# A change to a kernel

A Trainium2 kernel in raw Bass. Each change is traced through the code before it is run; then its result is given, and at the end why.

## The inputs

From the reference program:

~~~python
kernel_name = 'mk_gnn_resnorm_d1_gnn_r8_75daa1'
_drawn_inputs = setup_inputs
def setup_inputs(seed: int=0):
    np.random.seed(seed)
    _w = jnp.asarray
    def _rec_inputs():
        import jax
        import jax.numpy as jnp
        _gk = jax.random.key(seed)
        x = -6.415e-05 + 1 * jax.random.normal(jax.random.fold_in(_gk, 1), (6250, 512), jnp.float32)
        src = jax.random.randint(jax.random.fold_in(_gk, 2), (100000,), 0, 6250, jnp.int32)
        dst = jax.random.randint(jax.random.fold_in(_gk, 3), (100000,), 0, 6250, jnp.int32)
        _o = jnp.argsort(dst, stable=True)
        src = src[_o]
        dst = dst[_o]
        return (x, src, dst)
    x, src, dst = _rec_inputs()
    def _L0_gnn_setup():
        import jax, jax.numpy as jnp
        import numpy as np
        N, E, DM, H, DFF = (2500, 80000, 512, 8, 256)
        DK = DM // H
        def _layernorm(x, g, b, eps=1e-05):
            mu = jnp.mean(x, axis=-1, keepdims=True)
            var = jnp.mean(jnp.square(x - mu), axis=-1, keepdims=True)
            return (x - mu) * jax.lax.rsqrt(var + eps) * g + b
        key = jax.random.key(seed)
        ks = jax.random.split(key, 12)
        s = 0.02
        h = jax.random.normal(ks[0], (N, DM), dtype=jnp.float32)
        src = jax.random.randint(ks[1], (E,), 0, N, dtype=jnp.int32)
        dst = jnp.sort(jax.random.randint(ks[2], (E,), 0, N, dtype=jnp.int32))
        return {'h': h, 'src': src, 'dst': dst, 'Wq': jax.random.normal(ks[3], (DM, DM), dtype=jnp.float32) * s, 'Wk': jax.random.normal(ks[4], (DM, DM), dtype=jnp.float32) * s, 'Wv': jax.random.normal(ks[5], (DM, DM), dtype=jnp.float32) * s, 'Wo': jax.random.normal(ks[6], (DM, DM), dtype=jnp.float32) * s, 'ln1_g': jnp.ones((DM,), jnp.float32), 'ln1_b': jnp.zeros((DM,), jnp.float32), 'ln2_g': jnp.ones((DM,), jnp.float32), 'ln2_b': jnp.zeros((DM,), jnp.float32), 'W1': jax.random.normal(ks[7], (DM, DFF), dtype=jnp.float32) * s, 'b1': jnp.zeros((DFF,), jnp.float32), 'W2': jax.random.normal(ks[8], (DFF, DM), dtype=jnp.float32) * s, 'b2': jnp.zeros((DM,), jnp.float32)}
    _L0_gnn_all = _L0_gnn_setup()
    _L0_gnn_in = {k: v for k, v in _L0_gnn_all.items() if k in ('Wq', 'Wk', 'Wv', 'Wo', 'ln1_g', 'ln1_b', 'ln2_g', 'ln2_b', 'W1', 'b1', 'W2', 'b2')}
    del _L0_gnn_all
    return {'x': x, 'src': src, 'dst': dst, 'L0_gnn_Wq': _L0_gnn_in['Wq'], 'L0_gnn_Wk': _L0_gnn_in['Wk'], 'L0_gnn_Wv': _L0_gnn_in['Wv'], 'L0_gnn_Wo': _L0_gnn_in['Wo'], 'L0_gnn_ln1_g': _L0_gnn_in['ln1_g'], 'L0_gnn_ln1_b': _L0_gnn_in['ln1_b'], 'L0_gnn_ln2_g': _L0_gnn_in['ln2_g'], 'L0_gnn_ln2_b': _L0_gnn_in['ln2_b'], 'L0_gnn_W1': _L0_gnn_in['W1'], 'L0_gnn_b1': _L0_gnn_in['b1'], 'L0_gnn_W2': _L0_gnn_in['W2'], 'L0_gnn_b2': _L0_gnn_in['b2']}
def setup_inputs(seed=0):
    import zlib
    import numpy as np
    out = dict(_drawn_inputs(seed))
    spreads = {'L0_gnn_ln1_g': (1.0, 0.2),
     'L0_gnn_ln1_b': (0.0, 0.1),
     'L0_gnn_ln2_g': (1.0, 0.2),
     'L0_gnn_ln2_b': (0.0, 0.1),
     'L0_gnn_b1': (0.0, 0.752),
     'L0_gnn_b2': (0.0, 0.1)}
    factors = {'L0_gnn_Wq': 8.0, 'L0_gnn_Wk': 8.0}
    for name, (base, spread) in spreads.items():
        noise = np.random.default_rng([zlib.crc32(name.encode()), seed]).standard_normal(out[name].shape)
        drawn = base * np.exp(spread * noise) if base else spread * noise
        out[name] = jnp.asarray(drawn.astype(out[name].dtype))
    for name, factor in factors.items():
        out[name] = (out[name] * factor).astype(out[name].dtype)
    return out
~~~

## The kernel

This version passes the check below. Parts that the changes do not touch are left out, as marked.

~~~python
import concourse.bass as bass
from concourse import mybir
from contextlib import ExitStack
P = 128
NODES, EDGES, D, HEADS, DFF = 6250, 100000, 512, 8, 256
DK = D // HEADS
KC = D // P
FC = DFF // P
BLOCKS = -(-NODES // P)
TILES = 784
STEPS = 832
UN = 16
RUNS = 16
RL = STEPS // RUNS
RE = RL * P
GROUPS = 7
TROWS = GROUPS * P
XT = 53
DZ = DK + 1
W = HEADS * DZ
RING = 8
SKIP = 20000
BIG = 2.0 ** 126
EPS = 1e-5
SUM_HEADS = 4
MUL_HEADS = 4
def program(nc, a, out):
    f32, bf16, i32 = mybir.dt.float32, mybir.dt.bfloat16, mybir.dt.int32
    ALU, ACT, AX = mybir.AluOpType, mybir.ActivationFunctionType, mybir.AxisListType
    ds = bass.ds
    ctx = ExitStack()
    def sb(name, shape, dt=f32):
        return ctx.enter_context(nc.sbuf_tensor(name, shape, dt))
    def sem(name):
        return ctx.enter_context(nc.semaphore(name))
    def wait(eng, s, n):
        if not isinstance(n, int) or n > 0:
            eng.wait_ge(s, n)
            if eng is nc.gpsimd and not isinstance(n, int):
                eng.nop(nofuse=True)
# ... lines 41 to 47 left out
    def dram(name, shape, dt):
        return nc.dram_tensor(name, shape, dt, kind="Internal").ap()
# ... lines 50 to 54 left out
    with ctx:
        R = sb("R", [P, BLOCKS * W])
        E = sb("E", [P, (RL + 1) * P])
        wq = sb("wq", [P, KC, D])
# ... lines 59 to 61 left out
        ring = sb("ring", [P, RING, W])
        prod = sb("prod", [P, 4, W])
        oh = sb("oh", [P, 2, 8, P])
        loc = sb("loc", [P, 2, 8 * P], bf16)
        xt = sb("xt", [P, 2, KC, P])
        vout = sb("vout", [P, W])
        src_t = sb("src_t", [P, TROWS], i32)
        loc_t = sb("loc_t", [P, TROWS], bf16)
        inv_t = sb("inv_t", [P, TROWS], bf16)
        blk1 = sb("blk1", [1, STEPS], i32)
        blk3 = sb("blk3", [1, STEPS], i32)
        idx = sb("idx", [P, 2, UN], i32)
        ident = sb("ident", [P, P])
        iota_row = sb("iota_row", [P, P], bf16)
        iota_col = sb("iota_col", [P, 1])
        one = sb("one", [1, 1])
        b1_col = sb("b1_col", [P, FC])
        g1_col = sb("g1_col", [P, KC])
        o1_col = sb("o1_col", [P, KC])
        eps = sb("eps", [P, 1])
        est = sb("est", [P, HEADS, UN])
        junk = sb("junk", [P, DK])
        q_blk = R[:, :].rearrange("p (b w) -> p b w", w=W)
        wk = ring[:, 0:KC, 0:D]
        e_all = E[:, 0:HEADS * STEPS].rearrange("p (h s) -> p h s", h=HEADS)
        s_wk = sem("wk_in")
        s_w, s_w2, s_pc = sem("wq_in"), sem("weights_in"), sem("pool_constants")
        s_x = [sem(f"xt_in{i}") for i in range(2)]
        s_qps, s_kps = sem("q_product_done"), sem("k_product_done")
        s_qout, s_kout = sem("q_copied"), sem("k_copied")
        s_kst = [sem(f"k_stored{i}") for i in range(2)]
        s_tin, s_const, s_tab = sem("table_inputs_in"), sem("constants_ready"), sem("tables_done")
        s_tidx, s_tg = sem("tile_index_ready"), sem("edge_rows_in")
        s_tT, s_tTc = sem("table_transposed"), sem("table_copied")
        s_rows, s_tst, s_tld = sem("table_rows_ready"), sem("table_rows_stored"), sem("block_rows_in")
        s_dc = sem("vector_chain")
        chain = [0]
        def link(dve, ins):
            chain[0] += 1
            ins.then_inc(s_dc, 1)
            dve.wait_ge(s_dc, chain[0])
        TB = 34 * W
        N3 = GROUPS * P
        def tmp(n, cols=N3):
            return R[:, TB + n * N3:TB + n * N3 + cols]
        last_i, lastf, key = (E[:, i * TILES:(i + 1) * TILES] for i in range(3))
        rows_i = tmp(0, 3 * N3).bitcast(i32).rearrange("p (g w) -> p g w", g=GROUPS)
        dstf = tmp(3).rearrange("p (g w) -> p g w", g=GROUPS)
        prevf = tmp(4).rearrange("p (g w) -> p g w", g=GROUPS)
# ... lines 111 to 114 left out
        scol, tstep, bstep, base = (small[:, i * 8:i * 8 + GROUPS] for i in range(4))
        scol_i, tstep_i, bstep_i = (small[:, 32 + i * 8:32 + i * 8 + GROUPS].bitcast(i32) for i in range(3))
        iota_t = E[:, 4 * TILES:5 * TILES]
        iota_ti = E[:, 5 * TILES:6 * TILES].bitcast(i32)
        iota_ri = E[:, 6 * TILES:6 * TILES + P].bitcast(i32)
        iota_ci = E[:, 6 * TILES + P:6 * TILES + P + 1].bitcast(i32)
        kout = prod[:, 0:2, 0:D]
        x_tile = lambda t: a["xt"][ds(t, 1)].rearrange("a p k n -> p (a k) n")
        s_idx = [sem(f"k_index_columns_in{i}") for i in range(2)]
        s_loc = [sem(f"loc_in{i}") for i in range(2)]
        s_xv = sem("xt_for_v_in")
        def load_loc(sp, n, half):
            sp.dma_start(loc[:, half], loc_d[ds(n * 8 * P, 8 * P)].rearrange("(a w) -> a w", a=1)
                         .to_broadcast([P, 8 * P])).then_inc(s_loc[half], 16)
        def load_idx(sp, group, par):
            sp.dma_start(idx[:, par, :], src_t[:, ds(group * UN, UN)]).then_inc(s_idx[par], 16)
        with nc.psum_tensor("ps_q", [P, 2, D], f32) as ps_q, \
                nc.psum_tensor("ps_k", [P, 2, D], f32) as ps_k, \
                nc.psum_tensor("ps_t", [P, 2, D], f32) as ps_t, nc.Block(no_gpsimd_drain=True) as block:
            @block.sync
            def _(sp):
                sp.dma_start(last_i.bitcast(i32), a["tile_last"][0:1, :].to_broadcast([P, TILES])).then_inc(s_tin, 16)
                sp.dma_start(wq[:], a["wq"]).then_inc(s_w, 16)
                def load(t, slot):
                    wait(sp, s_kps, t - 1)
                    sp.dma_start(xt[:, slot], x_tile(t)).then_inc(s_x[slot], 16)
                def store(t, slot):
                    wait(sp, s_kout, t + 1)
                    sp.dma_start(k_tab[ds(t * P, P), :], kout[:, slot]).then_inc(s_kst[slot], 16)
                def pair(i):
                    for slot in range(2):
                        t = 2 * i + slot
                        load(t, slot)
                        if isinstance(t, int) and t == 0:
                            sp.dma_start(wk, a["wk"]).then_inc(s_wk, 16)
                        if isinstance(t, int) and t == 1:
                            sp.dma_start(wv[:], a["wv"]).then_inc(s_w2, 16)
                            sp.dma_start(w1[:], a["w1"]).then_inc(s_w2, 16)
                            sp.dma_start(w2[:], a["w2"]).then_inc(s_w2, 16)
                        if not (isinstance(t, int) and t == 0):
                            store(t - 1, 1 - slot)
                pair(0)
                with sp.Fori(1, 8) as i:
                    pair(i)
                sp.wait_ge(s_rows, 1)
                for n, t in enumerate((seg_d, loc_d)):
                    sp.dma_start(t.rearrange("(g p w) -> p g w", p=P, w=P), packed[:, n]).then_inc(s_tst, 16)
                with nc.allow_non_contiguous_dma(reason="896 block numbers, once"):
                    sp.dma_start(blk_d.rearrange("(g p) -> p g", p=P), bstep_i).then_inc(s_tst, 16)
                    sp.wait_ge(s_tst, 48)
# ... lines 165 to 169 left out
                load(BLOCKS - 1, 0)
                sp.wait_ge(s_tTc, 2 * GROUPS)
                for par in range(2):
                    load_idx(sp, par, par)
                    load_loc(sp, par, par)
                sp.wait_ge(s_kps, BLOCKS - 1)
                sp.dma_start(xt[:, 1], x_tile(0)).then_inc(s_xv, 16)
                store(BLOCKS - 2, 1)
                store(BLOCKS - 1, 0)
                sp.wait_ge(s_w2, 48)
                sp.wait_ge(s_tld, 32)
                sp.wait_ge(s_kst[0], 16 * (BLOCKS // 2 + 1))
                sp.wait_ge(s_kst[1], 16 * (BLOCKS // 2))
            @block.tensor
            def _(pe):
                pe.wait_ge(s_w, 16)
                def tile(i, slot):
                    t = 2 * i + slot
                    wait(pe, s_x[slot], 16 * (i + 1))
                    wait(pe, s_qout, t - 1)
                    wait(pe, s_kout, t - 1)
                    for ps, w, done in ((ps_q, wq, s_qps), (ps_k, wk, s_kps)):
                        if isinstance(t, int) and t == 0 and w is wk:
                            pe.wait_ge(s_wk, 16)
                        for c in range(KC):
                            last = nc.tensor.matmul(ps[:, slot, :], xt[:, slot, c, :], w[:, c, :],
                                                    start=(c == 0), stop=(c == KC - 1))
                        last.then_inc(done, 1)
                def pair(i):
                    tile(i, 0)
                    tile(i, 1)
                pair(0)
                with pe.Fori(1, 8) as i:
                    pair(i)
                pe.wait_ge(s_const, 1)
                pe.wait_ge(s_rows, 1)
                for g in range(GROUPS):
                    for n, what in ((0, srcf), (1, dstf)):
                        wait(pe, s_tTc, 2 * g + n - 1)
                        nc.tensor.transpose(ps_t[:, n, 0:P], what[:, g, :], ident[:]).then_inc(s_tT, 1)
                with pe.Fori(8, BLOCKS // 2) as i:
                    pair(i)
                tile(BLOCKS // 2, 0)
            @block.scalar
            def _(act):
                def tile(i, slot):
                    t = 2 * i + slot
                    wait(act, s_qps, t + 1)
                    nc.scalar.activation(q_blk[:, ds(t, 1), 0:D].rearrange("p a w -> p (a w)"),
                                         ps_q[:, slot, :], ACT.Copy).then_inc(s_qout, 1)
                    wait(act, s_kps, t + 1)
                    wait(act, s_kst[slot], 16 * i)
                    nc.scalar.activation(kout[:, slot, :], ps_k[:, slot, :], ACT.Copy).then_inc(s_kout, 1)
                def pair(i):
                    tile(i, 0)
                    tile(i, 1)
                pair(0)
                with act.Fori(1, 12) as i:
                    pair(i)
                act.wait_ge(s_tTc, 2 * GROUPS)
                act.wait_ge(s_tst, 48)
                with act.Fori(12, BLOCKS // 2) as i:
                    pair(i)
                tile(BLOCKS // 2, 0)
            @block.gpsimd
            def _(pool):
                nc.gpsimd.memset(ident[:], 0.0).then_inc(s_pc, 1)
                nc.gpsimd.iota(iota_ti, [[1, TILES]], base=0, channel_multiplier=0).then_inc(s_pc, 1)
                nc.gpsimd.iota(scol_i, [[P, GROUPS]], base=0, channel_multiplier=1).then_inc(s_pc, 1)
                nc.gpsimd.iota(iota_ri, [[1, P]], base=0, channel_multiplier=0).then_inc(s_pc, 1)
                nc.gpsimd.iota(iota_ci, [[0, 1]], base=0, channel_multiplier=1).then_inc(s_pc, 1)
                nc.gpsimd.memset(one[:], 1.0).then_inc(s_pc, 1)
                nc.gpsimd.memset(ring[:, KC:RING, :], 0.0)
                nc.gpsimd.memset(ring[:, 0:KC, D:W], 0.0)
                nc.gpsimd.memset(vout[:], 1.0)
                nc.gpsimd.memset(eps[:], EPS)
                pool.wait_ge(s_pc, 1)
                nc.gpsimd.affine_select(out=ident[:], in_=ident[:], compare_op=ALU.not_equal, fill=1.0,
                                        base=0, pattern=[[-1, P]], channel_multiplier=1).then_inc(s_const, 1)
                pool.wait_ge(s_tidx, 1)
                for g in range(GROUPS):
                    pool.indirect_dma_start(out=rows_i[:, g, :], out_offset=None, in_=a["edges"],
                                            in_offset=bass.IndirectOffsetOnAxis(ap=tstep_i[:, g:g + 1], axis=0),
                                            bounds_check=TILES - 1, oob_is_err=False).then_inc(s_tg, 16)
                pool.wait_ge(s_tg, 16 * GROUPS)
            @block.vector
            def _(dve):
                v = nc.vector
                dve.wait_ge(s_tin, 16)
                dve.wait_ge(s_pc, 6)
                v.tensor_copy(iota_row[:], iota_ri)
                v.tensor_copy(iota_col[:], iota_ci)
# ... lines 262 to 300 left out
        with nc.psum_tensor("ps_qx", [P, 4, D], f32) as ps_qx, \
                nc.psum_tensor("ps_v", [P, D], f32) as ps_v, nc.Block(no_gpsimd_drain=True) as block:
            @block.sync
            def _(sp):
                def body(i):
                    for par in range(2):
                        g = 2 * i + par
                        for half in range(2):
                            n = 2 * g + 2 + half
                            wait(sp, s_oh, n - 1)
                            load_loc(sp, n, half)
                        wait(sp, s_vout, g + 1)
                        sp.dma_start(v_tab[ds(g * P, P), :], vout[:]).then_inc(s_vst, 16)
                        sp.dma_start(xt[:, 1], x_tile(g + 1)).then_inc(s_xv, 16)
                        if not (isinstance(g, int) and g >= RL - 2):
                            wait(sp, s_mul, UN * (g + 1))
                            load_idx(sp, g + 2, par)
                repeat(sp, RL // 2 - 1, body)
                body(RL // 2 - 1)
                sp.wait_ge(s_vst, 16 * RL)
                for half in range(2):
                    sp.wait_ge(s_loc[half], 16 * (RL + 1))
                sp.wait_ge(s_xv, 16 * (RL + 1))
            @block.gpsimd
            def _(pool):
                bound = pool.to_reg(BLOCKS * P - 1)
                def body(i):
                    for par in range(2):
                        wait(pool, s_idx[par], 16 * (i + 1))
                        for u in range(UN):
                            s = UN * (2 * i + par) + u
                            wait(pool, s_mul, s - 7)
                            pool.indirect_dma_start(out=ring[:, u % RING, 0:D], out_offset=None, in_=k_tab,
                                                    in_offset=bass.IndirectOffsetOnAxis(ap=idx[:, par, u:u + 1], axis=0),
                                                    bounds_check=bound, oob_is_err=False).then_inc(s_k[u % RING], 16)
                repeat(pool, RL // 2, body)
            @block.tensor
            def _(pe):
                regs = [pe.alloc_register(f"pe_blk{u}") for u in range(8)]
                def body(i):
                    for half in range(2):
                        blk = load8(pe, regs, blk1, UN * i + 8 * half)
                        wait(pe, s_oh, 2 * i + half + 1)
                        for u in range(8):
                            s = UN * i + 8 * half + u
                            wait(pe, s_mul, s - 3)
                            nc.tensor.matmul(ps_qx[:, u % 4, :], oh[:, half, u, :],
                                             q_blk[:, ds(blk[u], 1), 0:D].rearrange("p a w -> p (a w)"),
                                             start=True, stop=True).then_inc(s_qx, 1)
                            if half and u % 2:
                                c = u // 2
                                if c == 0:
                                    wait(pe, s_xv, 16 * (i + 1))
                                last = nc.tensor.matmul(ps_v[:], xt[:, 1, c, :], wv[:, c, :],
                                                        start=(c == 0), stop=(c == KC - 1))
                                if c == KC - 1:
                                    last.then_inc(s_vps, 1)
                repeat(pe, RL, body)
            @block.vector
            def _(dve):
                def build(n, half):
                    wait(dve, s_loc[half], 16 * ((n - half) // 2 + 1) if isinstance(n, int) else 8 * (n - half) + 16)
                    wait(dve, s_qx, 8 * (n - 1))
                    nc.vector.tensor_scalar(oh[:, half].rearrange("p u w -> p (u w)"), loc[:, half],
                                            iota_col[:, 0:1], None, ALU.is_equal).then_inc(s_oh, 1)
                build(0, 0)
                def body(i):
                    for u in range(UN):
                        s = UN * i + u
                        if u == 4:
                            build(2 * i + 1, 1)
                        if u == 12:
                            build(2 * i + 2, 0)
                        wait(dve, s_qx, s + 1)
                        wait(dve, s_k[u % 8], 32 * i + 16 * (u // 8 + 1))
                        wait(dve, s_sum, s - 3)
                        nc.vector.tensor_tensor(prod[:, u % 4, 0:D], ps_qx[:, u % 4, :], ring[:, u % 8, 0:D],
                                                ALU.mult).then_inc(s_mul, 1)
                        if not (isinstance(s, int) and s == 0):
                            sums(s - 1, (u - 1) % UN)
                        if u == 10:
                            move(2 * i, 0)
                        if u == 2 and not isinstance(i, int):
                            move(2 * i - 1, 1)
                def sums(s, u):
                    wait(dve, s_mul, s + 1)
                    nc.vector.tensor_reduce(est[:, 0:SUM_HEADS, u], prod[:, u % 4, 0:SUM_HEADS * DK]
                                            .rearrange("p (h d) -> p h d", h=SUM_HEADS), AX.X, ALU.add).then_inc(s_red, 1)
                def move(n, half):
                    wait(dve, s_red, 8 * n + 8)
                    wait(dve, s_sum, 8 * n + 8)
                    nc.vector.tensor_tensor(e_all[:, :, ds(8 * n, 8)], est[:, :, 8 * half:8 * half + 8],
                                            inv_t[:, ds(8 * n, 8)].unsqueeze(1).to_broadcast([P, HEADS, 8]),
                                            ALU.add).then_inc(s_mc, 1)
                repeat(dve, RL, body)
                sums(STEPS - 1, UN - 1)
                move(2 * RL - 1, 1)
            @block.scalar
            def _(act):
                def body(i):
                    for u in range(UN):
                        s = UN * i + u
                        wait(act, s_mul, s + 1)
                        wait(act, s_mc, 2 * i - 1 + u // 8)
                        for h in range(SUM_HEADS, HEADS):
                            part = prod[:, u % 4, h * DK:(h + 1) * DK]
                            ins = nc.scalar.activation(part, part, ACT.Copy,
                                                       accum_out=est[:, h, u:u + 1])
                        ins.then_inc(s_sum, 1)
                    wait(act, s_vps, i + 1)
                    wait(act, s_vst, 16 * i)
                    nc.scalar.activation(vout[:].rearrange("p (h d) -> p h d", h=HEADS)[:, :, 0:DK],
                                         ps_v[:].rearrange("p (h d) -> p h d", h=HEADS), ACT.Copy).then_inc(s_vout, 1)
                repeat(act, RL, body)
        s_mi = sem("masks_in")
        s_sc, s_eT, s_eM = sem("scores_staged"), sem("scores_transposed"), sem("scores_masked")
        s_col, s_colT, s_row, s_rowT = sem("ends_ready"), sem("ends_transposed"), sem("carries_ready"), sem("carries_transposed")
        s_wc, s_bp = sem("columns_in"), sem("folded_bias_product")
        s_max, s_any = sem("maxima_done"), sem("starts_summed")
        s_dead, s_zero, s_wo = sem("maxima_used"), sem("sums_cleared"), sem("late_weights_in")
        sc_t = R[:, 0:RE]
        mx_t = R[:, RE:2 * RE]
        seg_t = R[:, 2 * RE:2 * RE + RE // 2 + 2].bitcast(bf16)
        work_end = 2 * RE + RE // 2 + 2
        stage = prod[:, 0:2, 0:D]
        cols = est[:, 0, 0:8]
        rows = oh[0:1, 0, :, :]
        e_runs = e_all.rearrange("p h (j c) -> p c h j", c=RL)
        def units(eng, unit):
            def pair(i):
                unit(2 * i, 0)
                unit(2 * i + 1, 1)
            repeat(eng, RL // 8, pair)
            unit(RL // 4 - 1, 0)
        gains = [wv[:, c, :] for c in range(4)] + [vout[:, 0:D]]
        cut = 4352
        z1, z2 = 5400, 11600
        sc_any = E[:, 0:z2 - z1]
        s_v = [sem(f"v_rows_in{i}") for i in range(RING)]
        s_idx3 = [sem(f"v_index_columns_in{i}") for i in range(2)]
        s_order = sem("index_table_reordered")
        src_c = xt[:].rearrange("p a k n -> p (a k n)")[:, 0:STEPS].bitcast(i32)
        def load_idx3(sp, c, par):
            sp.dma_start(idx[:, par, :], src_c[:, ds(c * RUNS, RUNS)]).then_inc(s_idx3[par], 16)
        def gather(pool, i, par, j, bound):
            s = UN * (2 * i + par) + j
            if j == 0:
                wait(pool, s_idx3[par], 16 * (i + 1))
            wait(pool, s_wd, s - 7)
            wait(pool, s_wa, s - 7)
            pool.indirect_dma_start(out=ring[:, j % RING, :], out_offset=None, in_=v_tab,
                                    in_offset=bass.IndirectOffsetOnAxis(ap=idx[:, par, j:j + 1], axis=0),
                                    bounds_check=bound, oob_is_err=False).then_inc(s_v[j % RING], 16)
        s_wd, s_wa = sem("vector_heads_weighted"), sem("scalar_heads_weighted")
        with nc.psum_tensor("ps_e", [P, 2, D], f32) as ps_e, \
                nc.psum_tensor("ps_c", [P, 2, D], f32) as ps_c, \
                nc.psum_tensor("ps_b", [P, D], f32) as ps_b, nc.Block(no_gpsimd_drain=True) as block:
            @block.sync
            def _(sp):
                for h in range(HEADS):
                    at = slice(h * RUNS, (h + 1) * RUNS)
                    sp.dma_start(seg_t[at, 0:RE], seg_d[0:RUNS * RE].rearrange("(j w) -> j w", j=RUNS)).then_inc(s_mi, 16)
                    with nc.allow_non_contiguous_dma(reason="the first slot of the next run, 16 values"):
                        sp.dma_start(seg_t[at, RE:RE + 1], seg_d[RE:(RUNS + 1) * RE].rearrange("(j w) -> j w", j=RUNS)[:, 0:1]).then_inc(s_mi, 16)
                sp.wait_ge(s_order, 1)
                for par in range(2):
                    load_idx3(sp, par, par)
                sp.dma_start(wq[:], a["wo"]).then_inc(s_wo, 16)
                for name, to in zip(("ln1_g", "ln1_b", "ln2_g", "ln2_b", "b2"), gains):
                    sp.dma_start(to, a[name].to_broadcast([P, D])).then_inc(s_wo, 16)
                for name, to in (("b1", b1_col), ("g1_col", g1_col), ("o1_col", o1_col)):
                    sp.dma_start(to[:], a[name]).then_inc(s_wc, 16)
                sp.wait_ge(s_wc, 48)
                sp.wait_ge(s_mi, 16 * 2 * HEADS)
                sp.wait_ge(s_wo, 16 * 6)
            @block.scalar
            def _(act):
                def unit(n, slot):
                    wait(act, s_eT, n - 1)
                    nc.scalar.activation(stage[:, slot, :].rearrange("p (c h j) -> p c h j", c=4, h=HEADS),
                                         e_runs[:, ds(4 * n, 4), :, :], ACT.Copy).then_inc(s_sc, 1)
                units(act, unit)
                act.wait_ge(s_mi, 16 * 2 * HEADS)
                for way in range(2):
                    nc.scalar.activation(mx_t, seg_t[:, way:RE + way], ACT.Copy, scale=2.0 ** -20,
                                         accum_out=cols[:, 2 * way + 1:2 * way + 2]).then_inc(s_any, 1)
                    act.wait_ge(s_any, way + 1)
                act.wait_ge(s_bp, 1)
                for j in range(FC):
                    nc.scalar.activation(b1_col[:, j:j + 1], ps_b[:, j:j + 1], ACT.Identity, bias=b1_col[:, j:j + 1])
                for c in range(KC):
                    nc.scalar.activation(w1[:, c, :], w1[:, c, :], ACT.Copy, scale=g1_col[:, c:c + 1])
                act.wait_ge(s_dead, 2)
                nc.scalar.activation(R[:, z1:z2], sc_any, ACT.Copy, scale=0.0).then_inc(s_zero, 1)
            @block.tensor
            def _(pe):
                def unit(n, slot):
                    wait(pe, s_sc, n + 1)
                    wait(pe, s_eM, n - 1)
                    for c in range(4):
                        ins = nc.tensor.transpose(ps_e[:, slot, c * P:(c + 1) * P],
                                                  stage[:, slot, c * P:(c + 1) * P], ident[:])
                    ins.then_inc(s_eT, 1)
                units(pe, unit)
                pe.wait_ge(s_wc, 48)
                for j in range(FC):
                    for c in range(KC):
                        ins = nc.tensor.matmul(ps_b[:, j:j + 1], w1[:, c, j * P:(j + 1) * P], o1_col[:, c:c + 1],
                                               start=(c == 0), stop=(c == KC - 1))
                ins.then_inc(s_bp, 1)
                for way in range(2):
                    pe.wait_ge(s_col, way + 1)
                    for n in range(2):
                        ins = nc.tensor.transpose(ps_c[0:1, 0, n * P:(n + 1) * P], cols[:, 2 * way + n:2 * way + n + 1], ident[:])
                    ins.then_inc(s_colT, 1)
                    pe.wait_ge(s_row, way + 1)
                    nc.tensor.matmul(ps_c[:, 1, 0:1], rows[0:1, 4 * way + 3, :], one[0:1, 0:1],
                                     start=True, stop=True).then_inc(s_rowT, 1)
            @block.gpsimd
            def _(pool):
                nc.gpsimd.tensor_copy(src_c.rearrange("p (c j) -> p c j", j=RUNS),
                                      src_t[:, 0:STEPS].rearrange("p (j c) -> p c j", c=RL)).then_inc(s_order, 1)
                for j in range(RING):
                    gather(pool, 0, 0, j, BLOCKS * P - 1)
                nc.gpsimd.memset(R[:, work_end:BLOCKS * W], 0.0).then_inc(s_zero, 1)
                pool.wait_ge(s_wo, 16 * 6)
                nc.gpsimd.tensor_tensor(gains[1], gains[1], gains[4], ALU.add)
                pool.wait_ge(s_max, 1)
                nc.gpsimd.tensor_tensor(E[:, cut:RE], sc_t[:, cut:RE], mx_t[:, cut:RE], ALU.subtract).then_inc(s_dead, 1)
                pool.wait_ge(s_dead, 2)
                nc.gpsimd.memset(R[:, z2:work_end], 0.0).then_inc(s_zero, 1)
            @block.vector
            def _(dve):
                v = nc.vector
                def unit(n, slot):
                    wait(dve, s_eT, n + 1)
                    v.tensor_copy(sc_t[:, ds(4 * P * n, 4 * P)], ps_e[:, slot, :]).then_inc(s_eM, 1)
                units(dve, unit)
                dve.wait_ge(s_eM, RL // 4)
                dve.wait_ge(s_mi, 16 * 2 * HEADS)
                for way, (reset, data) in enumerate(((seg_t[:, 0:RE], sc_t),
                                                         (seg_t[:, RE:0:-1], mx_t[:, ::-1]))):
                    end = RE - 1 if way == 0 else 0
                    trial = E[:, 0:RE] if way == 0 else E[:, 0:RE][:, ::-1]
                    link(dve, v.tensor_tensor_scan(trial, reset, data, -BIG, ALU.add, ALU.max))
                    v.tensor_copy(cols[:, 2 * way:2 * way + 1], E[:, end:end + 1])
                    dve.wait_ge(s_any, 2)
                    v.tensor_scalar(cols[:, 2 * way + 1:2 * way + 2], cols[:, 2 * way + 1:2 * way + 2],
                                    0.0, -BIG, ALU.is_lt, ALU.mult).then_inc(s_col, 1)
                    dve.wait_ge(s_colT, way + 1)
                    got, res, inc, carry = (rows[0:1, 4 * way + n, :] for n in range(4))
                    heads = lambda r: r.rearrange("a (h j) -> a h j", h=HEADS)
                    v.tensor_copy(got, ps_c[0:1, 0, 0:P])
                    link(dve, v.tensor_copy(res, ps_c[0:1, 0, P:2 * P]))
                    first = 0 if way == 0 else RUNS - 1
                    v.memset(carry, -BIG)
                    link(dve, v.memset(heads(res)[:, :, first:first + 1], -BIG))
                    if way == 0:
                        link(dve, v.tensor_tensor_scan(inc, res, got, -BIG, ALU.add, ALU.max))
                        v.tensor_copy(heads(carry)[:, :, 1:RUNS], heads(inc)[:, :, 0:RUNS - 1]).then_inc(s_row, 1)
                    else:
                        link(dve, v.tensor_tensor_scan(inc[:, ::-1], res[:, ::-1], got[:, ::-1], -BIG, ALU.add, ALU.max))
                        v.tensor_copy(heads(carry)[:, :, 0:RUNS - 1], heads(inc)[:, :, 1:RUNS]).then_inc(s_row, 1)
                    dve.wait_ge(s_rowT, way + 1)
                    link(dve, v.tensor_copy(cols[:, 4 + way:5 + way], ps_c[:, 1, 0:1]))
                    link(dve, v.tensor_tensor_scan(mx_t if way == 0 else mx_t[:, ::-1], reset, data,
                                                   cols[:, 4 + way:5 + way], ALU.add, ALU.max))
                v.memset(E[:, RE:RE + P], 0.0).then_inc(s_max, 1)
                v.tensor_tensor(E[:, 0:cut], sc_t[:, 0:cut], mx_t[:, 0:cut], ALU.subtract).then_inc(s_dead, 1)
                dve.wait_ge(s_dead, 2)
                v.memset(R[:, 0:z1], 0.0).then_inc(s_zero, 1)
        s_oh3 = sem("v_onehot_ready")
        s_exp, s_exT, s_exc = sem("weights_ready"), sem("weights_transposed"), sem("weights_copied")
        s_pv, s_acc = sem("step_summed"), sem("step_added")
        loc_c = loc_t[:, 0:STEPS].rearrange("p (j c) -> p j c", c=RL)
        oht = oh[:, 1, :, :]
        exs = oh[:, 0, 4:6, :]
        exl = oh[:, 0, 6:8, :]
        with nc.psum_tensor("ps_a", [P, 2, 2, D], f32) as ps_a, \
                nc.psum_tensor("ps_ex", [P, 2, D], f32) as ps_ex, nc.Block(no_gpsimd_drain=True) as block:
            @block.sync
            def _(sp):
                def body(i):
                    for par in range(2):
                        c = 2 * i + par
                        wait(sp, s_wd, UN * (c + 1))
                        wait(sp, s_wa, UN * (c + 1))
                        load_idx3(sp, c + 2, par)
                repeat(sp, RL // 2 - 1, body)
            @block.gpsimd
            def _(pool):
                bound = pool.to_reg(BLOCKS * P - 1)
                def body(i):
                    for par in range(2):
                        for j in range(UN):
                            if not (isinstance(i, int) and par == 0 and j < RING):
                                gather(pool, i, par, j, bound)
                repeat(pool, RL // 2, body)
            @block.scalar
            def _(act):
                def weights(c, slot):
                    wait(act, s_exT, c - 1)
                    nc.scalar.activation(exs[:, slot, :], E[:, ds(c * P, P)], ACT.Exp, scale=DK ** -0.5).then_inc(s_exp, 1)
                def copies(c, slot):
                    wait(act, s_exT, c + 1)
                    wait(act, s_wa, UN * (c - 1))
                    nc.scalar.activation(exl[:, slot, :], ps_ex[:, slot, 0:P], ACT.Copy).then_inc(s_exc, 1)
                weights(0, 0)
                copies(0, 0)
                def body(i):
                    for par in range(2):
                        c = 2 * i + par
                        for j in range(UN):
                            s = UN * c + j
                            if j == 6:
                                weights(c + 1, 1 - par)
                            if j == 12:
                                copies(c + 1, 1 - par)
                            if j == 0:
                                wait(act, s_exc, c + 1)
                            wait(act, s_v[j % 8], 32 * c + 16 * (j // 8 + 1))
                            wait(act, s_pv, s - 3)
                            for h in range(MUL_HEADS, HEADS):
                                ins = nc.scalar.activation(prod[:, j % 4, h * DZ:(h + 1) * DZ],
                                                           ring[:, j % 8, h * DZ:(h + 1) * DZ], ACT.Copy,
                                                           scale=exl[:, par, h * RUNS + j:h * RUNS + j + 1])
                            ins.then_inc(s_wa, 1)
                repeat(act, RL // 2, body)
            @block.tensor
            def _(pe):
                def turn(c, slot):
                    wait(pe, s_exp, c + 1)
                    wait(pe, s_wd, UN * (c - 1))
                    wait(pe, s_exc, c - 1)
                    nc.tensor.transpose(ps_ex[:, slot, 0:P], exs[:, slot, :], ident[:]).then_inc(s_exT, 1)
                turn(0, 0)
                def body(i):
                    for par in range(2):
                        c = 2 * i + par
                        for j in range(UN):
                            s = UN * c + j
                            if j == 10:
                                turn(c + 1, 1 - par)
                            if j % 2 == 0:
                                wait(pe, s_oh3, 8 * c + j // 2 + 1)
                            wait(pe, s_wd, s + 1)
                            wait(pe, s_wa, s + 1)
                            wait(pe, s_acc, s - 1)
                            for n in range(2):
                                ins = nc.tensor.matmul(ps_a[:, j % 2, n, 0:W // 2], oht[:, j % 8, :],
                                                       prod[:, j % 4, n * W // 2:(n + 1) * W // 2], start=True, stop=True)
                            ins.then_inc(s_pv, 1)
                repeat(pe, RL // 2, body)
            @block.vector
            def _(dve):
                v = nc.vector
                regs = [dve.alloc_register(f"dve_blk{u}") for u in range(8)]
                dve.wait_ge(s_zero, 4)
                late = [dve.alloc_register(f"dve_late{u}") for u in range(4)]
                def add(s, n, blk):
                    to = q_blk[:, ds(blk, 1), :].rearrange("p a (n w) -> p (a n) w", n=2)
                    wait(dve, s_pv, s + 1)
                    wait(dve, s_acc, s)
                    v.tensor_tensor(to, to, ps_a[:, n % 2, :, 0:W // 2], ALU.add).then_inc(s_acc, 1)
                def last_two(s):
                    dve.load(late, blk3[0:1, ds(s - 4, 4)])
                    return [dve.snap(r, min_val=0, max_val=BLOCKS - 1) for r in late[2:]]
                def body(i):
                    before = None if isinstance(i, int) else last_two(2 * UN * i)
                    for par in range(2):
                        c = 2 * i + par
                        for j in range(UN):
                            s = UN * c + j
                            wait(dve, s_pv, s - 3)
                            wait(dve, s_exc, c + 1)
                            wait(dve, s_v[j % 8], 32 * c + 16 * (j // 8 + 1))
                            n = MUL_HEADS
                            v.tensor_tensor(prod[:, j % 4, 0:n * DZ].rearrange("p (h d) -> p h d", h=n),
                                            ring[:, j % 8, 0:n * DZ].rearrange("p (h d) -> p h d", h=n),
                                            ps_ex[:, par, 0:P].rearrange("p (h j) -> p h j", h=HEADS)[:, 0:n, j:j + 1]
                                            .to_broadcast([P, n, DZ]), ALU.mult).then_inc(s_wd, 1)
                            if j % 2 == 0:
                                v.tensor_tensor(oht[:, j % 8:j % 8 + 2, :], iota_row[:].unsqueeze(1).to_broadcast([P, 2, P]),
                                                loc_c[:, j:j + 2, ds(c, 1)].to_broadcast([P, 2, P]),
                                                ALU.is_equal).then_inc(s_oh3, 1)
                            n = UN * par + j - 2
                            if n >= 0:
                                if n % 8 == 0:
                                    blk = load8(dve, regs, blk3, 2 * UN * i + n)
                                add(s - 2, n, blk[n % 8])
                            elif before:
                                add(s - 2, n % 2, before[n + 2])
                repeat(dve, RL // 2, body)
                for n, blk in enumerate(last_two(STEPS)):
                    add(STEPS - 2 + n, n, blk)
        s_xa = [sem(f"x_for_residual1_in{i}") for i in range(2)]
        s_xb = [sem(f"x_for_residual2_in{i}") for i in range(2)]
        s_st = [sem(f"out_stored{i}") for i in range(2)]
# ... lines 699 to 705 left out
        def pairs(k):
            return [E[:, (2 * k + n) * D:(2 * k + n + 1) * D] for n in range(2)]
# ... lines 708 to 715 left out
        with ExitStack() as banks, nc.Block(no_gpsimd_drain=True) as block:
            pb = lambda name: banks.enter_context(nc.psum_tensor(name, [P, D], f32))
# ... lines 718 to 728 left out
            def _(sp):
                def period(k, slot):
                    t = k + 1
                    if in_range(t):
                        p = 1 - slot
                        wait(sp, f_t1, t - 1)
                        sp.dma_start(xa[p], a["x"][ds(t * P, P), :]).then_inc(s_xa[p], 16)
                    t = k - 1
                    if in_range(t):
                        p = 1 - slot
                        wait(sp, f_y, t - 1)
                        sp.dma_start(xb[p], a["x"][ds(t * P, P), :]).then_inc(s_xb[p], 16)
                    t = k - 4
                    if in_range(t) and not (isinstance(t, int) and t == BLOCKS - 1):
                        store(t, slot, P)
                def store(t, p, n):
                    wait(sp, f_fin, t + 1)
                    sp.dma_start(out[ds(t * P, n), :], outb[p][0:n, :]).then_inc(s_st[p], 16)
                run(sp, period)
                store(BLOCKS - 1, 0, NODES - (BLOCKS - 1) * P)
                sp.wait_ge(s_st[0], 16 * (BLOCKS // 2 + 1))
                sp.wait_ge(s_st[1], 16 * (BLOCKS // 2))
# ... lines 751 to 794 left out
            def _(act):
                def root(s, src, done, n):
                    wait(act, src, n)
                    nc.scalar.activation(s[:, 8:9], s[:, 7:8], ACT.Sqrt, bias=eps[:]).then_inc(done, 1)
                def norm(s, x, src, done, n):
                    wait(act, src, n)
                    nc.scalar.activation(x, x, ACT.Identity, scale=s[:, 9:10], bias=s[:, 10:11]).then_inc(done, 1)
                def hidden(t, p, j):
                    wait(act, f_h, 2 * t + j + 1)
                    wait(act, f_f, t - 1)
                    nc.scalar.activation(hT[p][:, j * P:(j + 1) * P], ps_h[j][:, 0:P],
                                         ACT.Relu, bias=b1_col[:, j:j + 1]).then_inc(f_hr, 1)
                def period(k, slot):
                    t, p = k - 1, 1 - slot
                    if in_range(t):
                        wait(act, f_xT, t + 1)
                        wait(act, f_h, 2 * t - 2)
                        nc.scalar.activation(x1T[p], ps_xT[:], ACT.Copy).then_inc(f_xTc, 1)
                    t, p = k - 2, slot
                    if in_range(t):
                        root(stat[1][p], f_mv2, f_sd2, t + 1)
                        norm(stat[1][p], t2[p], f_rs2, f_n2, t + 1)
                    if in_range(k - 3):
                        root(stat[2][1 - slot], f_mv3, f_sd3, k - 2)
                    if in_range(k - 1):
                        hidden(k - 1, 1 - slot, 0)
                    if in_range(k):
                        root(stat[0][slot], f_mv1, f_sd1, k + 1)
                    if in_range(k - 1):
                        hidden(k - 1, 1 - slot, 1)
                    if in_range(k):
                        norm(stat[0][slot], x1[slot], f_rs1, f_n1, k + 1)
                    t, p = k + 1, 1 - slot
                    if in_range(t):
                        wait(act, f_aT, t + 1)
                        wait(act, f_o, t - 1)
                        nc.scalar.activation(aT[p], ps_aT[:], ACT.Copy).then_inc(f_aTc, 1)
                run(act, period)
            @block.gpsimd
            def _(pool):
                def period(k, slot):
                    t, p = k - 2, slot
                    if in_range(t):
                        wait(pool, f_g2, t + 1)
                        nc.gpsimd.tensor_tensor(t2[p], t2[p], o2, ALU.add).then_inc(f_o2, 1)
                        wait(pool, f_o2, t + 1)
                        wait(pool, s_xb[p], 8 * (t - p) + 16)
                        nc.gpsimd.tensor_tensor(t2[p], t2[p], xb[p], ALU.add).then_inc(f_y, 1)
                    t, p = k, slot
                    if in_range(t):
                        wait(pool, f_n1, t + 1)
                        wait(pool, f_t2, t - 1)
                        nc.gpsimd.tensor_tensor(x1b[p], x1[p], g1, ALU.mult).then_inc(f_g1, 1)
                        wait(pool, f_g1, t + 1)
                        nc.gpsimd.tensor_tensor(x1b[p], x1b[p], ob, ALU.add).then_inc(f_x1b, 1)
                run(pool, period)
            @block.vector
            def _(dve):
# ... lines 853 to 863 left out
                def shift(ln, p, n, done):
                    s = stat[ln][p]
                    wait(dve, f_rc[ln], n)
                    v.tensor_scalar(s[:, 10:11], s[:, 6:7], s[:, 9:10], -1.0, ALU.mult, ALU.mult).then_inc(done, 1)
                def period(k, slot):
                    new, now, mlp, end = (in_range(k + n) for n in (1, 0, -2, -3))
# ... lines 870 to 892 left out
                    if new:
                        wait(dve, f_rz, k + 2)
                        wait(dve, f_aT, k)
                        v.tensor_tensor(an[odd].rearrange("p (h d) -> p h d", h=HEADS), heads()[:, :, 0:DK],
                                        zr[:, odd, :].unsqueeze(2).to_broadcast([P, HEADS, DK]), ALU.mult).then_inc(f_an, 1)
                    if end:
                        mean_var(2, odd, k - 2, f_mv3)
# ... lines 900 to 912 left out
                    if mlp:
                        wait(dve, f_n2, k - 1)
                        v.tensor_tensor(t2[even], t2[even], g2, ALU.mult).then_inc(f_g2, 1)
                    if now:
                        inverse(0, even, f_sd1, k + 1)
                        shift(0, even, k + 1, f_rs1)
                    if end:
                        wait(dve, f_nm3, k - 2)
                        wait(dve, s_st[odd], 8 * (k - 3 - odd))
                        v.tensor_scalar(outb[odd], t2[odd], stat[2][odd][:, 9:10], stat[2][odd][:, 10:11],
                                        ALU.mult, ALU.add).then_inc(f_fin, 1)
                run(dve, period)
def kernel(**inputs):
# ... lines 926 to 942 left out
        "tile_last": np.ascontiguousarray(edges[1].reshape(TILES, P)[:, -1]).reshape(1, TILES),
# ... lines 944 to 953 left out
    aps = {k: nc.dram_tensor("in_" + k, v.shape, mybir.dt.from_np(v.dtype), kind="ExternalInput").ap()
           for k, v in arrays.items()}
    out = nc.dram_tensor("out_0", (NODES, D), mybir.dt.float32, kind="ExternalOutput").ap()
# ... lines 957 to 960 left out
~~~

## The check

Each version is built for the chip and then run in the instruction-level simulator with its race detector on. The run must end, and the outputs must be finite and agree with the reference within bounds. A version can fail by a data race, a semaphore race, a deadlock, NaN or inf, wrong values, a read of memory that it has not written, or a refusal by the build. The simulator fills memory that was never written with NaN and refuses most reads of bytes that still belong to an earlier tile.

## Change 1, to the kernel above

~~~diff
--- before.py
+++ after.py
@@ -85,7 +85,8 @@
         wk = ring[:, 0:KC, 0:D]
         e_all = E[:, 0:HEADS * STEPS].rearrange("p (h s) -> p h s", h=HEADS)
         s_wk = sem("wk_in")
-        s_w, s_w2, s_pc = sem("wq_in"), sem("weights_in"), sem("pool_constants")
+        s_w2, s_pc = sem("weights_in"), sem("pool_constants")
+        s_wq = [sem(f"wq_in{c}") for c in range(KC)]
         s_x = [sem(f"xt_in{i}") for i in range(2)]
         s_qps, s_kps = sem("q_product_done"), sem("k_product_done")
         s_qout, s_kout = sem("q_copied"), sem("k_copied")
@@ -133,8 +134,6 @@
                 nc.psum_tensor("ps_t", [P, 2, D], f32) as ps_t, nc.Block(no_gpsimd_drain=True) as block:
             @block.sync
             def _(sp):
-                sp.dma_start(last_i.bitcast(i32), a["tile_last"][0:1, :].to_broadcast([P, TILES])).then_inc(s_tin, 16)
-                sp.dma_start(wq[:], a["wq"]).then_inc(s_w, 16)
                 def load(t, slot):
                     wait(sp, s_kps, t - 1)
                     sp.dma_start(xt[:, slot], x_tile(t)).then_inc(s_x[slot], 16)
@@ -146,6 +145,9 @@
                         t = 2 * i + slot
                         load(t, slot)
                         if isinstance(t, int) and t == 0:
+                            for c in range(KC):
+                                sp.dma_start(wq[:, c], a["wq"][:, c]).then_inc(s_wq[c], 16)
+                            sp.dma_start(last_i.bitcast(i32), a["tile_last"][0:1, :].to_broadcast([P, TILES])).then_inc(s_tin, 16)
                             sp.dma_start(wk, a["wk"]).then_inc(s_wk, 16)
                         if isinstance(t, int) and t == 1:
                             sp.dma_start(wv[:], a["wv"]).then_inc(s_w2, 16)
@@ -182,7 +184,6 @@
                 sp.wait_ge(s_kst[1], 16 * (BLOCKS // 2))
             @block.tensor
             def _(pe):
-                pe.wait_ge(s_w, 16)
                 def tile(i, slot):
                     t = 2 * i + slot
                     wait(pe, s_x[slot], 16 * (i + 1))
@@ -192,6 +193,8 @@
                         if isinstance(t, int) and t == 0 and w is wk:
                             pe.wait_ge(s_wk, 16)
                         for c in range(KC):
+                            if isinstance(t, int) and t == 0 and w is wq:
+                                pe.wait_ge(s_wq[c], 16)
                             last = nc.tensor.matmul(ps[:, slot, :], xt[:, slot, c, :], w[:, c, :],
                                                     start=(c == 0), stop=(c == KC - 1))
                         last.then_inc(done, 1)
@@ -434,8 +437,7 @@
             unit(RL // 4 - 1, 0)
         gains = [wv[:, c, :] for c in range(4)] + [vout[:, 0:D]]
         cut = 4352
-        z1, z2 = 5400, 11600
-        sc_any = E[:, 0:z2 - z1]
+        z1, z2 = 3800, 8600
         s_v = [sem(f"v_rows_in{i}") for i in range(RING)]
         s_idx3 = [sem(f"v_index_columns_in{i}") for i in range(2)]
         s_order = sem("index_table_reordered")
@@ -490,8 +492,10 @@
                     nc.scalar.activation(b1_col[:, j:j + 1], ps_b[:, j:j + 1], ACT.Identity, bias=b1_col[:, j:j + 1])
                 for c in range(KC):
                     nc.scalar.activation(w1[:, c, :], w1[:, c, :], ACT.Copy, scale=g1_col[:, c:c + 1])
-                act.wait_ge(s_dead, 2)
-                nc.scalar.activation(R[:, z1:z2], sc_any, ACT.Copy, scale=0.0).then_inc(s_zero, 1)
+                act.wait_ge(s_max, 1)
+                nc.scalar.activation(R[:, 2 * RE:work_end], sc_t[:, 0:work_end - 2 * RE], ACT.Copy, scale=0.0).then_inc(s_dead, 1)
+                act.wait_ge(s_dead, 3)
+                nc.scalar.activation(R[:, z1:z2], E[:, 0:z2 - z1], ACT.Copy, scale=0.0).then_inc(s_zero, 1)
             @block.tensor
             def _(pe):
                 def unit(n, slot):
@@ -527,8 +531,8 @@
                 nc.gpsimd.tensor_tensor(gains[1], gains[1], gains[4], ALU.add)
                 pool.wait_ge(s_max, 1)
                 nc.gpsimd.tensor_tensor(E[:, cut:RE], sc_t[:, cut:RE], mx_t[:, cut:RE], ALU.subtract).then_inc(s_dead, 1)
-                pool.wait_ge(s_dead, 2)
-                nc.gpsimd.memset(R[:, z2:work_end], 0.0).then_inc(s_zero, 1)
+                pool.wait_ge(s_dead, 3)
+                nc.gpsimd.memset(R[:, z2:2 * RE], 0.0).then_inc(s_zero, 1)
             @block.vector
             def _(dve):
                 v = nc.vector
@@ -567,7 +571,7 @@
                                                    cols[:, 4 + way:5 + way], ALU.add, ALU.max))
                 v.memset(E[:, RE:RE + P], 0.0).then_inc(s_max, 1)
                 v.tensor_tensor(E[:, 0:cut], sc_t[:, 0:cut], mx_t[:, 0:cut], ALU.subtract).then_inc(s_dead, 1)
-                dve.wait_ge(s_dead, 2)
+                dve.wait_ge(s_dead, 3)
                 v.memset(R[:, 0:z1], 0.0).then_inc(s_zero, 1)
         s_oh3 = sem("v_onehot_ready")
         s_exp, s_exT, s_exc = sem("weights_ready"), sem("weights_transposed"), sem("weights_copied")
@@ -671,15 +675,16 @@
                         c = 2 * i + par
                         for j in range(UN):
                             s = UN * c + j
-                            wait(dve, s_pv, s - 3)
-                            wait(dve, s_exc, c + 1)
-                            wait(dve, s_v[j % 8], 32 * c + 16 * (j // 8 + 1))
-                            n = MUL_HEADS
-                            v.tensor_tensor(prod[:, j % 4, 0:n * DZ].rearrange("p (h d) -> p h d", h=n),
-                                            ring[:, j % 8, 0:n * DZ].rearrange("p (h d) -> p h d", h=n),
-                                            ps_ex[:, par, 0:P].rearrange("p (h j) -> p h j", h=HEADS)[:, 0:n, j:j + 1]
-                                            .to_broadcast([P, n, DZ]), ALU.mult).then_inc(s_wd, 1)
                             if j % 2 == 0:
+                                wait(dve, s_pv, s - 2)
+                                wait(dve, s_exc, c + 1)
+                                for u in (j, j + 1):
+                                    wait(dve, s_v[u % 8], 32 * c + 16 * (u // 8 + 1))
+                                n = MUL_HEADS
+                                v.tensor_tensor(prod[:, j % 4:j % 4 + 2, 0:n * DZ].rearrange("p s (h d) -> p s h d", h=n),
+                                                ring[:, j % 8:j % 8 + 2, 0:n * DZ].rearrange("p s (h d) -> p s h d", h=n),
+                                                ps_ex[:, par, 0:P].rearrange("p (h j) -> p j h", h=HEADS)[:, j:j + 2, 0:n]
+                                                .unsqueeze(3).to_broadcast([P, 2, n, DZ]), ALU.mult).then_inc(s_wd, 2)
                                 v.tensor_tensor(oht[:, j % 8:j % 8 + 2, :], iota_row[:].unsqueeze(1).to_broadcast([P, 2, P]),
                                                 loc_c[:, j:j + 2, ds(c, 1)].to_broadcast([P, 2, P]),
                                                 ALU.is_equal).then_inc(s_oh3, 1)
~~~

### Trace

1. The hunks, in order.
- H1: `s_w` is replaced by four semaphores `s_wq[0..3]`.
- H2, H3: the `last_i` and `wq` loads move behind `load(0, 0)`; `wq` arrives as four DMAs, one per `c`.
- H4, H5: the PE wait on `s_w` goes; `s_wq[c] >= 16` comes before each Q matmul of tile 0.
- H6: `z1, z2 = 3800, 8600`; `sc_any` is inlined.
- H7: ACT waits for `s_max >= 1`, zeroes `R[:, 2*RE:work_end]` (the bytes of `seg_t`) from `sc_t` with scale 0, adds 1 to `s_dead`, then waits for 3.
- H8, H9: Pool and DVE wait for `s_dead >= 3`; the Pool memset ends at `2 * RE`.
- H10: the DVE weighting covers two steps per instruction: `prod`, `ring`, `ps_ex`, `s_wd += 2`, wait `s_pv >= s - 2`.

2. H1 to H5. Does any matmul read `wq` before it lands? Each DMA `wq[:, c]` is [128, 512] with its own semaphore, incremented once by 16. The matmul of tile 0 on `w[:, c, :]` follows `pe.wait_ge(s_wq[c], 16)`. `pair(0)` runs outside `Fori`, so `t` is the int 0; later tiles come after all four waits on the PE stream. The removed `s_w` has no other printed use; the later `wo` load into `wq` uses `s_wo`. `last_i` is still guarded by `dve.wait_ge(s_tin, 16)`, with one printed increment of 16. `load(0, 0)` waits for -1, which `wait` skips, so the moved DMAs are issued without a new dependency.

3. H6 to H9, coverage. RL = 52, RE = 6656, 2·RE = 13312, work_end = 13312 + 3328 + 2 = 16642, BLOCKS·W = 49·520 = 25480. The zeroed ranges: DVE 0:3800, ACT 3800:8600, Pool 8600:13312, ACT 13312:16642, Pool 16642:25480. They tile `R` without gap or overlap. The new activation has 3330 fp32 columns on both sides, SBUF to SBUF, legal for ScalarE.

4. Are the sources finite, as scale 0 requires? `sc_t[:, 0:3330]` is written by `v.tensor_copy(sc_t[:, ds(4 * P * n, 4 * P)], ...)` for 13 units (6 pairs plus unit 12), 13·512 = 6656 columns. The subtracts already consume those values. `E[:, 0:4800]` spans the DVE part (0:4352) and the Pool part (4352:6656), a subset of the former 6200 columns. `s_dead >= 3` covers both writers. The DVE waits for `s_eM >= 13` before the scans, and `s_max` follows them, so the read of `sc_t` is ordered after its writes.

5. Does the early zeroing overwrite `seg_t` under a reader? Readers: the four long DVE scans through `reset`, and two ACT activations. Each scan is wrapped in `link`, so the DVE waits on `s_dc` for its completion before `v.memset(E[:, RE:RE + P], 0.0).then_inc(s_max, 1)` issues. The ACT readers are each followed by `act.wait_ge(s_any, way + 1)`. The DMA writes of `seg_t` were awaited through `s_mi`. The view is 3330 fp32 words, exactly 13312:16642. Both chains end before `act.wait_ge(s_max, 1)` passes.

6. Concurrent work after `s_max`: ACT, DVE and Pool all read `sc_t` (SBUF, reads only); DVE and Pool read `mx_t` = 6656:13312, which stops at the first column that ACT writes. No write meets a read there.

7. `s_dead`. Three increments of 1: DVE subtract, Pool subtract, new ACT activation. All three waits ask for 3, the total, so only the full set meets them. None of the increments depends on a `s_dead` wait, only on `s_max`, so no cycle forms. The DVE memset of 0:3800 overwrites what ACT read (0:3330), and the wait for 3 includes that read's completion.

8. `s_zero` still has four increments and `dve.wait_ge(s_zero, 4)`. The zeroing of 13312:16642 increments `s_dead`, not `s_zero`. Is it complete before `add` reads `q_blk`? The DVE itself passed `s_dead >= 3`, which counts it. That line orders it directly.

9. H10, shapes. For even j, `j % 4` is 0 or 2 and `j % 8` is 0, 2, 4 or 6, so the slices stay within 4 and 8 slots. Output and `ring` input are [128, 2, 4, 65]. `ps_ex` viewed as `p j h` is [128, 16, 8], sliced to [128, 2, 4], broadcast to [128, 2, 4, 65]. Element (s, h) reads column h·16 + j + s, the weight the former code used for step j + s. Three free dims, as in `e_runs` for ScalarE; one PSUM input only. The Trainium skill, "SBUF — State Buffer", states that partitions come from dim 0 alone; the later steps here (520, 65, 1 and 1, 16, 0) stay inside a row.

10. `prod` reuse. The pair (s, s+1) overwrites slots last read by the PE at steps s−4 and s−3, complete at `s_pv = s - 2`. Trips: s = 0, 2 skip the wait (first use); s = 4 waits 2 (steps 0, 1, slots 0, 1); s = 430 waits 428; s = 830 waits 828 (steps 826, 827, slots 2, 3). The count is exact. It also covers `oht[j%8 : j%8+2]`, last read at steps s−8 and s−7.

11. Can `s_pv >= s - 2` be met? PE step s−3 needs `s_wd >= s - 2` (already s), `s_acc >= s - 4` (adds through step s−5; adds through s−3 precede in DVE order), `s_oh3` of an earlier pair, and `s_wa >= s - 2`. In fact `add(s - 3)` at the preceding odd j already waited for `s_pv >= s - 2`. The new wait costs nothing.

12. The earlier gather wait, `s_v[(j+1) % 8]`: values 16 for j = 0..6 at c = 0, 32 for j = 8..14, 1664 at c = 51, j = 14, equal to 104 gathers per slot times 16. Gather s+1 waits `s_wd >= s - 6` and `s_wa >= s - 6`; `s_wd` is s, and ACT step s−7 depends only on earlier steps. j and j+1 share one `idx` half, whose load needs `s_wd >= 16(c-1)`, reached long before. No deadlock.

13. `s_wd` now takes even values only; total 416·2 = 832. Waits for odd values: PE `s + 1` at even s passes at s+2, when the pair is written. Pool `s - 7` at even s passes at s−6, which covers step s−8; at odd s the value s−7 is even and closes the pair holding s−8. SP's 16(c+1) and the `turn` wait 16(c−1) are exact. Is an odd threshold ambiguous? One engine increments `s_wd`, each by 2 on completion of the instruction that does the work, so one fixed increment crosses each threshold. A compute increment of 2 is new; the Trainium skill, "Trainium Kernel Development and Optimization", gives 1 for compute semaphores and does not say that the build refuses 2, which leaves a small risk.

14. `ps_ex` bank `par`: the DVE reads after `s_exc >= c + 1`, so ACT's copy of that bank is complete; the overwrite by `turn(c + 2)` waits `s_wd >= 16(c+1)`. The waits dropped at odd j are each subsumed by the even-j ones. `repeat` and `load8` are partly left out and unchanged.

15. Forecast. No fault is found on any schedule. The riskiest new access is the ACT write over `seg_t`, closed by `link` on the last scan followed by `act.wait_ge(s_max, 1)`; next the paired write to `prod`, closed by `wait(dve, s_pv, s - 2)`. The residual risks are the increment of 2 against odd waits and the 4-D operand at build. The version is expected to pass.

Verdict before the run: it passes the check (chance of passing: 82 in 100).

### Result

The version passed the check.

## Why change 1 passed

A near version failed with a data race:

~~~text
RaceCondition: Single-core race (core 0)
WRITE(R) without proper synchronization with prior op READ(R) which is Activation instruction #3500, but this WRITE is only synchronized with Activation instructions through #3493.
Prior Instruction I-1974 : ACT Activation wait:S[maxima_done]>=1 out=[dt.float32@R_set+13312:[[25480, 128], [1, 3330]]] in=[dt.float32@R_set:[[25480, 128], [1, 3330]], 0, 0, 0] func=ActivationFunctionType.Copy  update:S[sums_cleared]++1
Current Instruction I-2158 : DVE Memset wait:S[maxima_used]>=2 out=[dt.float32@R_set:[[25480, 128], [1, 3800]]] mode=Const constant=0  update:S[sums_cleared]++1
~~~

From that version to this one:

~~~diff
--- before.py
+++ after.py
@@ -494,6 +494,6 @@
                     nc.scalar.activation(w1[:, c, :], w1[:, c, :], ACT.Copy, scale=g1_col[:, c:c + 1])
                 act.wait_ge(s_max, 1)
-                nc.scalar.activation(R[:, 2 * RE:work_end], sc_t[:, 0:work_end - 2 * RE], ACT.Copy, scale=0.0).then_inc(s_zero, 1)
-                act.wait_ge(s_dead, 2)
+                nc.scalar.activation(R[:, 2 * RE:work_end], sc_t[:, 0:work_end - 2 * RE], ACT.Copy, scale=0.0).then_inc(s_dead, 1)
+                act.wait_ge(s_dead, 3)
                 nc.scalar.activation(R[:, z1:z2], E[:, 0:z2 - z1], ACT.Copy, scale=0.0).then_inc(s_zero, 1)
             @block.tensor
@@ -532,5 +532,5 @@
                 pool.wait_ge(s_max, 1)
                 nc.gpsimd.tensor_tensor(E[:, cut:RE], sc_t[:, cut:RE], mx_t[:, cut:RE], ALU.subtract).then_inc(s_dead, 1)
-                pool.wait_ge(s_dead, 2)
+                pool.wait_ge(s_dead, 3)
                 nc.gpsimd.memset(R[:, z2:2 * RE], 0.0).then_inc(s_zero, 1)
             @block.vector
@@ -572,5 +572,5 @@
                 v.memset(E[:, RE:RE + P], 0.0).then_inc(s_max, 1)
                 v.tensor_tensor(E[:, 0:cut], sc_t[:, 0:cut], mx_t[:, 0:cut], ALU.subtract).then_inc(s_dead, 1)
-                dve.wait_ge(s_dead, 2)
+                dve.wait_ge(s_dead, 3)
                 v.memset(R[:, 0:z1], 0.0).then_inc(s_zero, 1)
         s_oh3 = sem("v_onehot_ready")
@@ -660,5 +660,5 @@
                 v = nc.vector
                 regs = [dve.alloc_register(f"dve_blk{u}") for u in range(8)]
-                dve.wait_ge(s_zero, 5)
+                dve.wait_ge(s_zero, 4)
                 late = [dve.alloc_register(f"dve_late{u}") for u in range(4)]
                 def add(s, n, blk):
~~~

The delicate place is the new ScalarE instruction `nc.scalar.activation(R[:, 2 * RE:work_end], sc_t[:, 0:work_end - 2 * RE], ACT.Copy, scale=0.0)`. It writes columns 13312:16642 of `R`, but it also reads `sc_t`, columns 0:3330 of the same `R`. `v.memset(R[:, 0:z1], 0.0)` then overwrites columns 0:3800 from another engine.

The rule comes from the Trainium skill, "Trainium Architecture — The Big Picture": engines run in parallel and synchronize only through semaphores. A read counts even with scale 0.

The order is kept by `.then_inc(s_dead, 1)` on that activation and `dve.wait_ge(s_dead, 3)`. Three is the total of the increments, so the memset starts only after both subtracts and this read are complete.

The near version shows the gap. I-1974 reads 3330 columns of `R` and updates `sums_cleared`; I-2158, the memset of 3800 columns, waits only for `maxima_used >= 2`, which the two subtracts alone meet. Its `dve.wait_ge(s_zero, 5)` came after the memset, too late for this pair.

In the kernel before the change, the zeroing activation read only `E`, after `act.wait_ge(s_dead, 2)`, so two counts were enough.

The increment of 2 on `s_wd` passed the build and the simulator; on a chip it is not run.

The trace in hindsight. The forecast was right. Step 7 decided it: the memset of 0:3800 overwrites what ScalarE read, and the wait for 3 includes that read. Step 15 ranked the write over `seg_t` as the riskiest access, while the near version broke on the read of `sc_t` by the same instruction. The result settles both open doubts for the build and the simulator: `then_inc(s_wd, 2)` against odd thresholds, and the [128, 2, 4, 65] operands. Steps 10 to 13 rested on `repeat`, which is left out, running each trip once in order; step 4 took finite scores from their existing use.

To carry over. When an added instruction borrows a buffer as a dummy source, as a copy with scale 0 does, list who overwrites that source next and check that the writer's wait counts the new reader's increment.
